# Graph attention layer, causal self-attention and a top-2 mixture of experts

A Trainium2 kernel in raw Bass, and a series of changes to it. Each change is traced through the code, then its result is given.

Phase 1 runs 32 groups of four batches through a software pipeline: `body(g, p, G, A, T)` does graph attention for group g, causal attention for a = g - 1 and the residual and routing tail for t = g - 2. SP loads, PE multiplies and transposes into eight PSUM banks, ACT and DVE evacuate them, and the Pool does normalization arithmetic, residual adds and indirect scatters of routed rows into `routed`. Phase 2 walks NT = 264 tiles of 128 routed rows through the gated expert layers, with four `xt` and `ys` slots and two slots of most other buffers, and the Pool scatters weighted rows into `parts`. A last loop adds `base_d` and the two parts for each group and stores the result. Cross-engine order comes from named semaphores; most thresholds are computed from the group or tile index, and those around the loops are constants.

## The inputs

The reference program's inputs, by name, type and shape:

~~~text
x: float32 [128, 128, 128]
adj: bool [128, 128, 128]
L0_gnn_W: float32 [128, 128]
L0_gnn_att_src: float32 [1, 4, 1, 32]
L0_gnn_att_dst: float32 [1, 4, 1, 32]
L0_ffn_ln1_w: float32 [128]
L0_ffn_ln2_w: float32 [128]
L0_ffn_wq: float32 [128, 128]
L0_ffn_wk: float32 [64, 128]
L0_ffn_wv: float32 [64, 128]
L0_ffn_wo: float32 [128, 128]
L0_ffn_router_w: float32 [8, 128]
L0_ffn_w1: float32 [8, 341, 128]
L0_ffn_w2: float32 [8, 128, 341]
L0_ffn_w3: float32 [8, 341, 128]
~~~

## The kernel

This version passes the check below. Parts that the changes do not touch are left out, as marked.

~~~python
from contextlib import ExitStack
import numpy as np
import concourse.bass as bass
from concourse import mybir
from concourse.alu_op_type import AluOpType as ALU
F32 = mybir.dt.float32
BF16 = mybir.dt.bfloat16
U8 = mybir.dt.uint8
U32 = mybir.dt.uint32
I32 = mybir.dt.int32
ACT = mybir.ActivationFunctionType
AX = mybir.AxisListType
B, L, C = 128, 128, 128
NH, HD = 4, 32
NE, HID = 8, 341
GB = 4
NG = B // GB
GW, HW = HD + 2, HD + 1
SKEW = HD - 1
HC = [(0, 128), (128, 128), (256, HID - 256)]
ROW = C + 2
REGION = B + 1
NT = 2 * B + NE
TOK = B * L
BIG = float(2.0 ** 100)
EPS_LN, EPS_RMS, EPS_TOP = 1e-5, 1e-6, 1e-9
ROUTE = 28
def tables():
# ... lines 29 to 33 left out
    cos, sin = np.tile(cos, (NH, 1)), np.tile(sin, (NH, 1))
# ... lines 35 to 47 left out
def gnn_moe_block(nc, x, adj, W, WT, att_src, att_dst, ln1, ln2, wq, wqr, wk, wkr, wv, wo, router,
                  w1, w3, w2, rope_h, ident_h, causal_h, before_h, small_h, tileno_h, out):
    ctx = ExitStack()
    with ctx:
        def sb(name, shape, dt=F32):
            return ctx.enter_context(nc.sbuf_tensor(name, shape, dt))
        def sem(name):
            return ctx.enter_context(nc.semaphore(name))
        def two(name, shape, dt=F32):
            return [sb(f"{name}{i}", shape, dt) for i in range(2)]
        def dram(name, shape):
            return nc.dram_tensor(name, shape, F32, kind="Internal").ap()
# ... lines 60 to 132 left out
        bank = [ctx.enter_context(nc.psum_tensor(f"bank{i}", [128, 512], F32)) for i in range(8)]
        g0, g1, g2, g3, a0, a1, a3, t2 = bank
        gp = [g0, g1]
        h1_p, h3_p, x_p, hs_p, y_p = [g0, g1], [g2, g3], a0, a1, [a3, t2]
        names = """ld_c ld_w prep0 prep prep_ps half_ ready wscale xl0 xl1 al0 al1
        mask st_g mv_g ve_g rstd xn xnT_ps xnT hp_ps hE P_ps t u m1 e1 pT1_ps pT1 pv1 ri1 og x1
        st_a mv_a norm_a z hN hT_ps hT proj qa qb qT ka kb kk kd kp vE s_ps m2 e2
        pT2_ps pT2 pv2 ri2 y yT_ps yT wo_ps x2 sq ve_t r3 fx fT_ps fT lg_ps route e8 onehot
        rank_ps base bst0 bst1 sc0 sc1 padst padsc table
        tab xq0 xq1 xq2 xq3 xtr xT h1 h3 htr sg hu hsT yp ys zs0 zs1 zs2 zs3
        ci0 ci1 csum cnt_ cout ost0 ost1 turn_dve turn_pool""".split()
        S = {n: sem("s_" + n) for n in names}
        block = ctx.enter_context(nc.Block())
        def heads(ps, at, n):
            a = ps[:, 0:1]
            return bass.AP(a.tensor, a.offset + at, [a.ap[0], [128 + SKEW, NH], [1, n]])
        def late(v, k):
            return not isinstance(v, int) or v >= k
        def phase1(eng, body):
            body(0, 0, True, False, False)
            body(1, 1, True, True, False)
            with eng.Fori(1, NG // 2) as i:
                g = i * 2
                body(g, 0, True, True, True)
                body(g + 1, 1, True, True, True)
            body(NG, 0, False, True, True)
            body(NG + 1, 1, False, False, True)
        NCONST = 17 + 2 * NH
        @block.sync
        def _(sp):
            loads = [(ident[:], ident_h), (tmp_f[:, 0, :], causal_h), (tmp_f[:, 1, :], before_h),
                     (small[:], small_h), (tileno[:], tileno_h), (rope[:].rearrange("p a b -> p (a b)"), rope_h),
                     (ln1c[:], ln1.rearrange("(c a) -> c a", a=1)), (ln2c[:], ln2.rearrange("(c a) -> c a", a=1)),
                     (w_oc[:], W), (wv_s[:], wv), (wo_s[:], wo), (wh[:, :, 0:HD], WT.rearrange("c (h d) -> c h d", h=NH))]
            loads += [(projw[:, i, :], s) for i, s in enumerate((wq, wqr, wk, wkr))]
            for d, s in loads:
                sp.dma_start(d, s).then_inc(S["ld_c"], 16)
            sp.wait_ge(S["prep0"], 2)
            sp.dma_start(rout[:, 0:NE], router).then_inc(S["ld_c"], 16)
            for h in range(NH):
                sp.dma_start(att[h * HD:(h + 1) * HD, h:h + 1], att_src[h]).then_inc(S["ld_c"], 16)
                sp.dma_start(att[h * HD:(h + 1) * HD, NH + h:NH + h + 1], att_dst[h]).then_inc(S["ld_c"], 16)
            assert len(loads) + 1 + 2 * NH == NCONST
            def body(g, p, G, A, T):
                if G:
                    if late(g, 2):
                        sp.wait_ge(S["x1"], 4 * (g - 1))
                        sp.wait_ge(S["mask"], g - 1)
                    sp.dma_start(xs[p][:], x[bass.ds(g * GB, GB)].rearrange("b l c -> l b c")).then_inc(S[f"xl{p}"], 16)
                    sp.dma_start(adj8[p][:], adj[bass.ds(g * GB, GB)].rearrange("b l c -> l b c")).then_inc(S[f"al{p}"], 16)
                if isinstance(g, int) and g == 0:
                    sp.dma_start(w1_s[:], w1).then_inc(S["ld_w"], 16)
                    sp.dma_start(w3_s[:], w3).then_inc(S["ld_w"], 16)
                    for c, (o, n) in enumerate(HC):
                        sp.dma_start(w2_s[0:n, :, c, :], w2[:, o:o + n, :].rearrange("e p c -> p e c")).then_inc(S["ld_w"], 16)
                    sp.wait_ge(S["ready"], 2)
                    sp.dma_start(routed[NE * REGION * L:, :].rearrange("(i p) c -> p i c", p=L),
                                 padx[:, NE:2 * NE, :]).then_inc(S["padst"], 16)
                if T:
                    t = g - 2
                    sp.wait_ge(S["base"], t + 1)
                    sp.dma_start(base_d[bass.ds(t * GB * L, GB * L), :].rearrange("(b l) c -> l b c", l=L),
                                 bs[p][:]).then_inc(S[f"bst{p}"], 16)
            phase1(sp, body)
            sp.wait_ge(S["table"], 1)
            sp.wait_ge(S["padst"], 16)
            sp.wait_ge(S["sc0"], 8 * 16 * NG // 2)
            sp.wait_ge(S["sc1"], 8 * 16 * NG // 2)
            sp.wait_ge(S["padsc"], 16 * NE)
            by_tile = routed.rearrange("(n p) c -> n p c", p=L)
            with sp.Fori(0, NT // 4) as i:
                k = i * 4
                for r in range(4):
                    tile = sp.value_load(tri[0:1, bass.ds(k + r, 1)], min_val=0, max_val=NE * REGION + NE - 1)
                    sp.wait_ge(S[f"zs{r}"], 4 * k)
                    sp.dma_start(xt[r][:], by_tile[bass.ds(tile, 1)].rearrange("a p c -> p (a c)")).then_inc(S[f"xq{r}"], 16)
            sp.wait_ge(S["bst0"], 16 * (NG // 2))
            sp.wait_ge(S["bst1"], 16 * (NG // 2))
            for r in range(4):
                sp.wait_ge(S[f"zs{r}"], 16 * NT // 4)
            srcs = [base_d.rearrange("(b l) c -> l b c", l=L)] + [
                parts[i * TOK:(i + 1) * TOK, :].rearrange("(b l) c -> l b c", l=L) for i in range(2)]
            with sp.Fori(0, NG // 2) as i:
                g = i * 2
                for p in range(2):
                    sp.wait_ge(S["cout"], g)
                    for d, s in zip(c_in[p], srcs):
                        sp.dma_start(d[:], s[:, bass.ds((g + p) * GB, GB), :]).then_inc(S[f"ci{p}"], 16)
        @block.gpsimd
        def _(pool):
            pool.memset(att[:], 0.0).then_inc(S["prep0"], 1)
            pool.memset(rout[:], 0.0).then_inc(S["prep0"], 1)
            pool.memset(half[:], -0.5).then_inc(S["half_"], 1)
            pool.memset(hE[:], 1.0).then_inc(S["ready"], 0 + 1)
            pool.memset(padx[:], 0.0).then_inc(S["prep0"], 1)
            pool.wait_ge(S["prep0"], 3)
            pool.iota(padx[:, :, C].bitcast(I32), pattern=[[L, 2 * NE]], base=2 * TOK,
                      channel_multiplier=1).then_inc(S["ready"], 1)
            pool.memset(vE[:], 1.0).then_inc(S["ready"], 1)
            pool.memset(kbd[:], 0.0).then_inc(S["ready"], 1)
            pool.wait_ge(S["half_"], 1)
            pool.wait_ge(S["ready"], 4)
            def norm_step(ins, a, n):
                ins.then_inc(S["norm_a"], 1)
                pool.wait_ge(S["norm_a"], 7 * a + n)
            def body(g, p, G, A, T):
                a, t = g - 1, g - 2
                if G:
                    if late(g, 1):
                        pool.wait_ge(S["P_ps"], 4 * g)
                    pool.wait_ge(S[f"al{p}"], (g - p) * 8 + 16)
                    pool.sem_inc(S["turn_pool"], 1)
                    pool.tensor_scalar(mask[:], adj8[p][:], BIG, -BIG, ALU.mult, ALU.add).then_inc(S["mask"], 1)
                    pool.wait_ge(S["mv_g"], 4 * g + 4)
                    if late(g, 1):
                        pool.wait_ge(S["xn"], 4 * g)
                    pool.sem_inc(S["turn_pool"], 1)
                    pool.tensor_scalar(ve_g[:], mv_g[:, :, 1], EPS_LN, None, ALU.add).then_inc(S["ve_g"], 1)
                    pool.wait_ge(S["ve_g"], g + 1)
                    pool.tensor_tensor(rstd[:], ve_g[:], half[:], ALU.pow).then_inc(S["rstd"], 1)
                if A:
                    pool.wait_ge(S["mv_a"], 4 * a + 4)
                    if late(a, 1):
                        pool.wait_ge(S["hN"], 4 * a)
                    v = mv_a[:, :, 1]
                    pool.sem_inc(S["turn_pool"], 1)
                    norm_step(pool.tensor_scalar(va[:, 0, :], v, EPS_LN, None, ALU.add), a, 1)
                    norm_step(pool.tensor_tensor(r1[:], va[:, 0, :], half[:], ALU.pow), a, 2)
                    norm_step(pool.tensor_tensor(va[:, 1, :], v, r1[:], ALU.mult), a, 3)
                    norm_step(pool.tensor_tensor(va[:, 2, :], va[:, 1, :], r1[:], ALU.mult), a, 4)
                    pool.sem_inc(S["turn_pool"], 1)
                    norm_step(pool.tensor_scalar(va[:, 3, :], va[:, 2, :], EPS_RMS, None, ALU.add), a, 5)
                    norm_step(pool.tensor_tensor(r2[:], va[:, 3, :], half[:], ALU.pow), a, 6)
                    norm_step(pool.tensor_tensor(r12[:], r1[:], r2[:], ALU.mult), a, 7)
                if T:
                    pool.wait_ge(S["sq"], 4 * t + 4)
                    pool.sem_inc(S["turn_pool"], 1)
                    pool.tensor_scalar(ve_t[:], ms[:], 1.0 / C, EPS_RMS, ALU.mult, ALU.add).then_inc(S["ve_t"], 1)
                    if late(t, 1):
                        pool.wait_ge(S["fx"], 8 * t)
                    pool.wait_ge(S["ve_t"], t + 1)
                    pool.tensor_tensor(r3[:], ve_t[:], half[:], ALU.pow).then_inc(S["r3"], 1)
                def add_x1(j):
                    pool.wait_ge(S["og"], 4 * g + j + 1)
                    if j == 0 and late(g, 2):
                        pool.wait_ge(S["hN"], 4 * (g - 1))
                        pool.wait_ge(S["base"], g - 1)
                    pool.tensor_tensor(x1[p][:, j, :], xs[p][:, j, :], og[:, j, :], ALU.add).then_inc(S["x1"], 1)
                if T:
                    pool.wait_ge(S["x2"], t + 1)
                    if late(t, 2):
                        pool.wait_ge(S[f"bst{p}"], 8 * (t - p))
                    pool.tensor_tensor(bs[p][:], x1[p][:], x2[:], ALU.add).then_inc(S["base"], 1)
                if G:
                    add_x1(0)
                    add_x1(1)
                if T:
                    pool.wait_ge(S["route"], ROUTE * t + ROUTE)
                    pool.sem_inc(S["turn_pool"], 1)
                    for k in range(2):
                        for j in range(GB):
                            i = k * GB + j
                            pool.indirect_dma_start(routed, bass.IndirectOffsetOnAxis(slot[p][:, i:i + 1], 0),
                                                    fx[k][p][:, j, :], None).then_inc(S[f"sc{p}"], 16)
                if G:
                    add_x1(2)
                    add_x1(3)
            phase1(pool, body)
            pool.wait_ge(S["tab"], 1)
            for e in range(NE):
                pool.indirect_dma_start(routed, bass.IndirectOffsetOnAxis(padi[:, e:e + 1], 0),
                                        padx[:, e, :], None).then_inc(S["padsc"], 16)
            with pool.Fori(0, NT // 4) as i:
                k = i * 4
                for r in range(4):
                    pool.wait_ge(S["ys"], k + r + 1)
                    pool.sem_inc(S["turn_pool"], 1)
                    pool.indirect_dma_start(parts, bass.IndirectOffsetOnAxis(xt[r][:, C:C + 1].bitcast(I32), 0),
                                            ys[r][:], None).then_inc(S[f"zs{r}"], 16)
        @block.scalar
        def _(act):
            def body(g, p, G, A, T):
                a, t = g - 1, g - 2
                if T:
                    act.wait_ge(S["yT_ps"], t + 1)
                    if late(t, 1):
                        act.wait_ge(S["wo_ps"], t)
                    act.activation(yT[:].rearrange("c b l -> c (b l)"), t2[:], ACT.Copy).then_inc(S["yT"], 1)
                if G:
                    act.wait_ge(S["xnT_ps"], g + 1)
                    if late(g, 1):
                        act.wait_ge(S["P_ps"], 4 * g)
                    act.activation(xnT[:].rearrange("c b l -> c (b l)"), g3[:], ACT.Copy).then_inc(S["xnT"], 1)
                if A:
                    act.wait_ge(S["hT_ps"], a + 1)
                    if late(a, 1):
                        act.wait_ge(S["proj"], 5 * a)
                    act.activation(hT[:].rearrange("c b l -> c (b l)"), a3[:], ACT.Copy).then_inc(S["hT"], 1)
                if G:
                    act.wait_ge(S["hp_ps"], g + 1)
# ... lines 333 to 335 left out
                    for i in range(2):
                        act.activation(hE[:, 2 * i:2 * i + 2, 0:NH * GW].rearrange("p b (h w) -> p b h w", w=GW)[:, :, :, 0:HD + 1],
                                       gp[i][:, 0:2 * NH * (HD + 1)].rearrange("p (b h w) -> p b h w", b=2, h=NH),
                                       ACT.Copy).then_inc(S["hE"], 1)
                if A:
                    act.wait_ge(S["proj"], 5 * a + 5)
                    if late(a, 1):
                        act.wait_ge(S["pv2"], 4 * a)
                    act.activation(vE[:, :, 0:NH * HW].rearrange("p b (h w) -> p b h w", w=HW)[:, :, :, 0:HD],
                                   a1[:].rearrange("p (b h w) -> p b h w", b=GB, h=NH), ACT.Copy).then_inc(S["vE"], 1)
                if A:
                    act.wait_ge(S["kk"], a + 1)
                    if late(a, 1):
                        act.wait_ge(S["s_ps"], 4 * a)
                    for h in (2, 3):
                        o = slice(h * HD, (h + 1) * HD)
                        act.activation(kbd[o, :, h, :], kk[o, :, :], ACT.Copy).then_inc(S["kp"], 1)
                if T:
                    act.wait_ge(S["fT_ps"], t + 1)
                    if late(t, 1):
                        act.wait_ge(S["lg_ps"], t)
                    act.activation(fT[:].rearrange("c b l -> c (b l)"), t2[:], ACT.Copy).then_inc(S["fT"], 1)
                def exp1(j):
                    act.wait_ge(S["m1"], 4 * g + j + 1)
                    if late(g, 1) or j >= 2:
                        act.wait_ge(S["pT1_ps"], 4 * g + j - 1)
                    for h in range(NH):
                        last = act.activation(p1[j % 2][:, h, :], ub[j % 2][:, h, :], ACT.Exp, bias=nm1[:, j, h:h + 1])
                    last.then_inc(S["e1"], 1)
                def exp2(j):
                    act.wait_ge(S["m2"], 4 * a + j + 1)
                    if late(a, 1) or j >= 2:
                        act.wait_ge(S["pT2_ps"], 4 * a + j - 1)
                    for h in range(NH):
                        last = act.activation(p2[j % 2][:, h, :], a0[:, h * L:(h + 1) * L], ACT.Exp, bias=nm2[:, j, h:h + 1])
                    last.then_inc(S["e2"], 1)
                def out1(j):
                    act.wait_ge(S["pT1_ps"], 4 * g + j + 1)
                    if late(g, 1) or j >= 2:
                        act.wait_ge(S["pv1"], 4 * g + j - 1)
                    act.activation(pT1[j % 2][:].rearrange("c b l -> c (b l)"), g2[:], ACT.Copy).then_inc(S["pT1"], 1)
                def out2(j):
                    act.wait_ge(S["pT2_ps"], 4 * a + j + 1)
                    if late(a, 1) or j >= 2:
                        act.wait_ge(S["pv2"], 4 * a + j - 1)
                    act.activation(pT2[j % 2][:].rearrange("c b l -> c (b l)"), a1[:], ACT.Copy).then_inc(S["pT2"], 1)
                if G:
                    exp1(0)
# ... lines 384 to 397 left out
                if isinstance(g, int) and g == 1:
                    act.wait_ge(S["ld_w"], 16 * 5)
                    act.activation(w1_s[:], w1_s[:], ACT.Copy, scale=ln2c[:]).then_inc(S["wscale"], 1)
                    act.activation(w3_s[:], w3_s[:], ACT.Copy, scale=ln2c[:]).then_inc(S["wscale"], 1)
            act.wait_ge(S["ready"], 4)
            act.wait_ge(S["prep"], 1)
            phase1(act, body)
            def gate(k, q):
                act.wait_ge(S["h1"], k + 1)
                if late(k, 2):
                    act.wait_ge(S["hu"], k - 1)
                act.activation(sg[q][:], h1_p[q][:, 0:HID], ACT.Silu).then_inc(S["sg"], 1)
            def out_h(k, q):
                act.wait_ge(S["htr"], k + 1)
                if late(k, 2):
                    act.wait_ge(S["yp"], k - 1)
                act.activation(hsT[q][:, 0:2, :].rearrange("p a b -> p (a b)"), hs_p[:, 0:256], ACT.Copy)
                act.activation(hsT[q][0:HC[2][1], 2, :], hs_p[0:HC[2][1], 256:384], ACT.Copy).then_inc(S["hsT"], 1)
            gate(0, 0)
            gate(1, 1)
            out_h(0, 0)
            with act.Fori(1, NT // 2) as i:
                k = i * 2
                for q in range(2):
                    gate(k + q, q)
                    out_h(k + q - 1, 1 - q)
            out_h(NT - 1, 1)
            with act.Fori(0, NG // 2) as i:
                g = i * 2
                for p in range(2):
                    act.wait_ge(S["cout"], g + p + 1)
                    act.dma_start(out[bass.ds((g + p) * GB, GB)].rearrange("b l c -> l b c"), c_o[p][:]).then_inc(S[f"ost{p}"], 16)
            act.wait_ge(S["ost0"], 16 * (NG // 2))
            act.wait_ge(S["ost1"], 16 * (NG // 2))
        @block.vector
        def _(dve):
# ... lines 434 to 447 left out
            dve.wait_ge(S["prep"], 1)
            dve.wait_ge(S["ready"], 4)
            def body(g, p, G, A, T):
                a, t, pa = g - 1, g - 2, 1 - p
                n_route = [0]
                def link(ins, last=True):
                    n_route[0] += 1
                    ins.then_inc(S["route"], 1)
                    if last:
                        dve.wait_ge(S["route"], ROUTE * t + n_route[0])
# ... lines 458 to 497 left out
                if T:
# ... lines 499 to 503 left out
                    dve.tensor_tensor(x2[:].rearrange("p b c -> p (b c)"), t2[:],
                                      z[p][:].rearrange("p b c -> p (b c)"), ALU.add).then_inc(S["x2"], 1)
                    dve.wait_ge(S["x2"], t + 1)
                    for j in range(GB):
                        if j or late(t, 1):
                            dve.wait_ge(S["sq"], 4 * t + j)
                        dve.tensor_tensor_reduce(out=sq[:], in0=x2[:, j, :], in1=x2[:, j, :], scale=1.0, scalar=0.0,
                                                 op0=ALU.mult, op1=ALU.add, accum_out=ms[:, j:j + 1]).then_inc(S["sq"], 1)
                if T:
                    dve.wait_ge(S["r3"], t + 1)
# ... lines 514 to 519 left out
                if A:
                    def turn(dst, src, i, n):
                        dve.wait_ge(S["proj"], 5 * a + n)
                        return dve.tensor_tensor(dst[:], src[:].rearrange("c (b l) -> c b l", b=GB),
                                                 rope[:, i, :].unsqueeze(1).broadcast_to([C, GB, L]), ALU.mult)
                    if late(a, 1):
                        dve.wait_ge(S["s_ps"], 4 * a)
                        dve.wait_ge(S["kp"], 2 * a)
                        dve.wait_ge(S["kd"], 2 * a)
                    turn(qa, a0, 0, 1).then_inc(S["qa"], 1)
                    turn(qb, a1, 1, 2).then_inc(S["qb"], 1)
                    dve.wait_ge(S["qa"], a + 1)
                    dve.wait_ge(S["qb"], a + 1)
                    dve.tensor_tensor(qT[:], qa[:], qb[:], ALU.add).then_inc(S["qT"], 1)
                    turn(ka, a3, 2, 3).then_inc(S["ka"], 1)
                    turn(kb, a0, 3, 4).then_inc(S["kb"], 1)
                    dve.wait_ge(S["ka"], a + 1)
                    dve.wait_ge(S["kb"], a + 1)
                    dve.tensor_tensor(kk[:], ka[:], kb[:], ALU.add).then_inc(S["kk"], 1)
                    dve.wait_ge(S["kk"], a + 1)
                    for h in (0, 1):
                        o = slice(h * HD, (h + 1) * HD)
                        dve.tensor_copy(kbd[o, :, h, :], kk[o, :, :]).then_inc(S["kd"], 1)
                def scores1(j):
                    dve.wait_ge(S["P_ps"], 4 * g + j + 1)
# ... lines 545 to 547 left out
                    dve.tensor_tensor(tb[:], gp[j % 2][:].rearrange("p (h l) -> p h l", h=NH),
                                      hE[:, j, 0:NH * GW].rearrange("p (h w) -> p h w", w=GW)[:, :, HD:HD + 1].broadcast_to([L, NH, L]),
                                      ALU.add).then_inc(S["t"], 1)
                    dve.wait_ge(S["t"], 4 * g + j + 1)
                    if late(g, 1) or j >= 2:
# ... lines 553 to 557 left out
                    if late(g, 1) and j == 0:
                        dve.wait_ge(S["e1"], 4 * g)
                    dve.tensor_reduce(nm1[:, j, :], u[:], AX.X, ALU.max, negate=True).then_inc(S["m1"], 1)
                def max2(j):
                    dve.wait_ge(S["s_ps"], 4 * a + j + 1)
                    if late(a, 1) and j == 0:
                        dve.wait_ge(S["e2"], 4 * a)
                    dve.tensor_reduce(nm2[:, j, :], a0[:].rearrange("p (h l) -> p h l", h=NH), AX.X, ALU.max,
                                      negate=True).then_inc(S["m2"], 1)
                def mix(j, ps, pv, ri, s_ri, dst, s_dst, one, n):
                    dve.wait_ge(S[pv], 4 * n + j + 1)
                    dve.reciprocal(ri[:, j, :], heads(ps, one, 1).rearrange("p h a -> p (h a)")).then_inc(S[s_ri], 1)
                    dve.wait_ge(S[s_ri], 4 * n + j + 1)
                    dve.tensor_tensor(dst[:, j, :].rearrange("p (h d) -> p h d", h=NH), heads(ps, 0, HD),
                                      ri[:, j, :].unsqueeze(2).broadcast_to([L, NH, HD]), ALU.mult).then_inc(S[s_dst], 1)
                def mix1(j):
                    if late(g, 1) and j == 0:
                        dve.wait_ge(S["x1"], 4 * g)
                    mix(j, g3, "pv1", ri1, "ri1", og, "og", GW - 1, g)
                def mix2(j):
                    if late(a, 2) and j == 0:
                        dve.wait_ge(S["yT_ps"], a - 1)
                    mix(j, a3, "pv2", ri2, "ri2", y[pa], "y", HD, a)
# ... lines 581 to 609 left out
                def route2():
                    dve.wait_ge(S["rank_ps"], t + 1)
                    link(dve.tensor_tensor(pos[:], t2[:, 0:GB * NE].rearrange("p (b e) -> p b e", e=NE),
                                           runc[1 - p][:].unsqueeze(1).broadcast_to([L, GB, NE]), ALU.add), False)
                    link(dve.tensor_tensor(runc[p][:], t2[:, GB * NE:(GB + 1) * NE], runc[1 - p][:], ALU.add))
                    for k in range(2):
                        link(dve.tensor_tensor(mp[:, k], oh[:, k], pos[:], ALU.mult), k == 1)
                    link(dve.tensor_reduce(slotf[:], mp[:].rearrange("p k b e -> p (k b) e"), AX.X, ALU.add))
                    link(dve.tensor_copy(slot[p][:], slotf[:]))
# ... lines 619 to 640 left out
            def link(ins):
                steps[0] += 1
                ins.then_inc(S["csum"], 1)
                dve.wait_ge(S["csum"], steps[0])
            end = runc[(NG - 1) % 2]
            link(dve.tensor_scalar(padi[:], end[:], partno, None, ALU.add))
            dve.nop().then_inc(S["tab"], 1)
            link(dve.tensor_tensor(cnt[:], end[:], region0, ALU.subtract))
            link(dve.tensor_scalar(cnti[:], cnt[:], float(L - 1), None, ALU.add))
# ... lines 650 to 666 left out
            def out_x(k, q):
                dve.wait_ge(S["xtr"], k + 1)
                if late(k, 2):
                    dve.wait_ge(S["h3"], k - 1)
                dve.tensor_copy(xT[q][:], x_p[:, 0:128]).then_inc(S["xT"], 1)
            def gated(k, q):
                dve.wait_ge(S["h3"], k + 1)
                dve.wait_ge(S["sg"], k + 1)
                if late(k, 2):
                    dve.wait_ge(S["htr"], k - 1)
                dve.tensor_tensor(hu[q][:], h3_p[q][:, 0:HID], sg[q][:], ALU.mult).then_inc(S["hu"], 1)
            def weigh(k, r, wrapped):
                dve.wait_ge(S["yp"], k + 1)
                if wrapped:
                    dve.wait_ge(S[f"zs{r}"], 4 * (k - r))
                dve.tensor_scalar(ys[r][:], y_p[r % 2][:, 0:C], xt[r][:, C + 1:C + 2], None, ALU.mult).then_inc(S["ys"], 1)
            def step(k, r, first, last):
                if not last:
                    out_x(k + 1, (r + 1) % 2)
                gated(k, r % 2)
                if not first:
                    weigh(k - 1, (r - 1) % 4, True)
            out_x(0, 0)
            for k in range(4):
                step(k, k, k == 0, False)
            with dve.Fori(1, NT // 4 - 1) as i:
                k = i * 4
                for r in range(4):
                    step(k + r, r, False, False)
            for r in range(4):
                step(NT - 4 + r, r, False, r == 3)
            weigh(NT - 1, 3, True)
            def total(g, p, later):
                dve.wait_ge(S[f"ci{p}"], 24 * (g - p) + 48)
                b_, y0, y1 = c_in[p]
                if later:
                    dve.wait_ge(S[f"ost{p}"], 8 * (g - p))
                dve.tensor_tensor(c_s[p][:], y0[:], y1[:], ALU.add).then_inc(S["cnt_"], 1)
                dve.wait_ge(S["cnt_"], g + 1)
                dve.tensor_tensor(c_o[p][:], c_s[p][:], b_[:], ALU.add).then_inc(S["cout"], 1)
            with dve.Fori(0, NG // 2) as i:
                g = i * 2
                for p in range(2):
                    total(g + p, p, True)
        @block.tensor
        def _(pe):
            pe.wait_ge(S["ld_c"], 16 * NCONST)
            pe.matmul(a0[:, 0:2 * NH], w_oc[:], att[:], start=True, stop=True).then_inc(S["prep_ps"], 1)
            pe.wait_ge(S["prep"], 1)
            pe.wait_ge(S["ready"], 4)
            def flip(ps, src, n=GB):
                for j in range(n):
                    last = pe.transpose(ps[:, j * 128:(j + 1) * 128], src[:, j, 0:128], ident[:])
                return last
            def body(g, p, G, A, T):
                a, t, pa = g - 1, g - 2, 1 - p
                if T:
# ... lines 724 to 751 left out
                if A:
# ... lines 753 to 756 left out
                    hTf = hT[:].rearrange("c b l -> c (b l)")
                    pe.matmul(a0[:], projw[:, 0, :], hTf, start=True, stop=True).then_inc(S["proj"], 1)
                    pe.matmul(a1[:], projw[:, 1, :], hTf, start=True, stop=True).then_inc(S["proj"], 1)
                    pe.matmul(a3[:], projw[:, 2, :], hTf, start=True, stop=True).then_inc(S["proj"], 1)
                    pe.wait_ge(S["qa"], a + 1)
                    pe.matmul(a0[:], projw[:, 3, :], hTf, start=True, stop=True).then_inc(S["proj"], 1)
                    pe.wait_ge(S["qb"], a + 1)
                    for j in range(GB):
                        last = pe.matmul(a1[:, j * C:(j + 1) * C], hT[:, j, :], wv_s[:], start=True, stop=True)
                    last.then_inc(S["proj"], 1)
                def term1(j):
                    pe.wait_ge(S["mask"], g + 1)
                    if j < 2:
                        pe.wait_ge(S["hE"], 2 * g + 2)
                    else:
                        pe.wait_ge(S["t"], 4 * g + j - 1)
                    ps = gp[j % 2]
                    pe.matmul(ps[:].rearrange("p (h l) -> p h l", h=NH), identb[:],
                              mask[:, j, :].unsqueeze(1).broadcast_to([L, NH, L]), start=True, stop=False)
                    for h in range(NH):
                        last = pe.matmul(ps[:, h * L:(h + 1) * L], wd[:, h, :], xnT[:, j, :], start=False, stop=h == NH - 1)
                    last.then_inc(S["P_ps"], 1)
                def score2(j):
                    if j == 0:
                        pe.wait_ge(S["qT"], a + 1)
                        pe.wait_ge(S["kd"], 2 * a + 2)
                        pe.wait_ge(S["kp"], 2 * a + 2)
                    else:
                        pe.wait_ge(S["e2"], 4 * a + j)
                    pe.matmul(a0[:].rearrange("p (h l) -> p h l", h=NH), identb[:],
                              causal[:].unsqueeze(1).broadcast_to([L, NH, L]), start=True, stop=False)
                    pe.matmul(a0[:], qT[:, j, :], kbd[:, j].rearrange("c h l -> c (h l)"), start=False, stop=True).then_inc(S["s_ps"], 1)
                def probs1(j):
                    pe.wait_ge(S["e1"], 4 * g + j + 1)
                    if late(g, 1) or j:
                        pe.wait_ge(S["pT1"], 4 * g + j)
                    flip(g2, p1[j % 2]).then_inc(S["pT1_ps"], 1)
                def probs2(j):
                    pe.wait_ge(S["e2"], 4 * a + j + 1)
                    if j:
                        pe.wait_ge(S["pT2"], 4 * a + j)
                    else:
                        pe.wait_ge(S["vE"], a + 1)
                    flip(a1, p2[j % 2]).then_inc(S["pT2_ps"], 1)
                def values1(j):
                    pe.wait_ge(S["pT1"], 4 * g + j + 1)
                    if j:
                        pe.wait_ge(S["og"], 4 * g + j)
                    for h in range(NH):
                        o = h * (GW - SKEW)
                        last = pe.matmul(g3[:, h * 128:(h + 1) * 128], pT1[j % 2][:, h, :], hE[:, j, o:o + 128], start=True, stop=True)
                    last.then_inc(S["pv1"], 1)
                def values2(j):
                    pe.wait_ge(S["pT2"], 4 * a + j + 1)
                    if j:
                        pe.wait_ge(S["y"], 4 * a + j)
                    else:
                        pe.wait_ge(S["ka"], a + 1)
                    for h in range(NH):
                        o = h * (HW - SKEW)
                        last = pe.matmul(a3[:, h * 128:(h + 1) * 128], pT2[j % 2][:, h, :], vE[:, j, o:o + 128], start=True, stop=True)
                    last.then_inc(S["pv2"], 1)
# ... lines 819 to 857 left out
            def turn_x(k, r):
                pe.wait_ge(S[f"xq{r}"], 4 * (k - r) + 16)
                if late(k, 1):
                    pe.wait_ge(S["xT"], k)
                pe.transpose(x_p[:, 0:128], xt[r][:, 0:C], ident[:]).then_inc(S["xtr"], 1)
            def up(w, ps, k, q, e, s, used):
                if late(k, 2):
                    pe.wait_ge(S[used], k - 1)
                pe.matmul(ps[q][:, 0:HID], xT[q][:], w[:, bass.ds(e, 1), :].rearrange("c a n -> c (a n)"),
                          start=True, stop=True).then_inc(S[s], 1)
            def turn_h(k, q):
                pe.wait_ge(S["hu"], k + 1)
                if late(k, 1):
                    pe.wait_ge(S["hsT"], k)
                for c, (o, n) in enumerate(HC):
                    last = pe.transpose(hs_p[0:n, c * 128:(c + 1) * 128], hu[q][:, o:o + n], ident[:])
                last.then_inc(S["htr"], 1)
            def down(k, q, e):
                pe.wait_ge(S["hsT"], k + 1)
                if late(k, 2):
                    pe.wait_ge(S["ys"], k - 1)
                for c, (o, n) in enumerate(HC):
                    last = pe.matmul(y_p[q][:, 0:C], hsT[q][0:n, c, :], w2_s[0:n, bass.ds(e, 1), c, :].rearrange("p a c -> p (a c)"),
                                     start=c == 0, stop=c == 2)
                last.then_inc(S["yp"], 1)
            def expert(k):
                return pe.value_load(exi[0:1, bass.ds(k, 1)], min_val=0, max_val=NE - 1)
            def step(k, r, first, last):
                e = expert(k)
                q = r % 2
                if not last:
                    turn_x(k + 1, (r + 1) % 4)
                pe.wait_ge(S["xT"], k + 1)
                up(w1_s, h1_p, k, q, e, "h1", "sg")
                if not first:
                    turn_h(k - 1, 1 - q)
                up(w3_s, h3_p, k, q, e, "h3", "hu")
                if not first:
                    down(k - 1, 1 - q, expert(k - 1))
# ... lines 897 to 907 left out
def kernel(**inputs):
# ... lines 909 to 911 left out
    tb = tables()
    wqh = a["ffn_wq"].reshape(NH, HD, C)
    wkh = np.repeat(a["ffn_wk"].reshape(NH // 2, HD, C), 2, 0)
    wvh = np.repeat(a["ffn_wv"].reshape(NH // 2, HD, C), 2, 0)
    def turned(w):
        return np.concatenate([w[:, HD // 2:], w[:, :HD // 2]], 1)
    def cols(w):
        return w.reshape(C, C).T
    arrays = {
        "x": a["x"], "adj": a["adj"], "W": a["gnn_W"], "WT": a["gnn_W"].T,
        "att_src": a["gnn_att_src"].reshape(NH, HD, 1), "att_dst": a["gnn_att_dst"].reshape(NH, HD, 1),
        "ln1": a["ffn_ln1_w"], "ln2": a["ffn_ln2_w"], "wq": cols(wqh), "wqr": cols(turned(wqh)),
        "wk": cols(wkh), "wkr": cols(turned(wkh)), "wv": cols(wvh), "wo": a["ffn_wo"].T, "router": a["ffn_router_w"].T,
        "w1": a["ffn_w1"].transpose(2, 0, 1), "w3": a["ffn_w3"].transpose(2, 0, 1), "w2": a["ffn_w2"].transpose(0, 2, 1),
        "rope_h": tb["rope"], "ident_h": tb["ident"], "causal_h": tb["causal"], "before_h": tb["before"],
        "small_h": tb["small"], "tileno_h": tb["tileno"],
    }
    arrays = {"in_" + k: np.ascontiguousarray(v) for k, v in arrays.items()}
    nc = bacc.Bacc("TRN2", target_bir_lowering=False, num_devices=1)
    args = [nc.dram_tensor(k, v.shape, mybir.dt.from_np(v.dtype), kind="ExternalInput").ap() for k, v in arrays.items()]
    out = nc.dram_tensor("out_0", (B, L, C), F32, kind="ExternalOutput").ap()
# ... lines 933 to 936 left out
~~~

## The check

Each version is built for the chip and then run in the instruction-level simulator with its race detector on. The run must end, and the outputs must be finite and agree with the reference within bounds. A version can fail by a data race (a PSUM bank conflict among them), a semaphore race, a deadlock, NaN or inf, wrong values, a read of memory that it has not written, or a refusal by the build. The simulator fills memory that was never written with NaN and refuses most reads of bytes that still belong to an earlier tile.

## Change 1, to the kernel above

~~~diff
--- before.py
+++ after.py
@@ -139,7 +139,7 @@
         st_a mv_a norm_a z hN hT_ps hT proj qa qb qT ka kb kk kd kp vE s_ps m2 e2
         pT2_ps pT2 pv2 ri2 y yT_ps yT wo_ps x2 sq ve_t r3 fx fT_ps fT lg_ps route e8 onehot
         rank_ps base bst0 bst1 sc0 sc1 padst padsc table
-        tab xq0 xq1 xq2 xq3 xtr xT h1 h3 htr sg hu hsT yp ys zs0 zs1 zs2 zs3
+        tab xq0 xq1 xq2 xq3 xtr xT h1 h3 htr sg hu hsA hsD yp ys zs0 zs1 zs2 zs3
         ci0 ci1 csum cnt_ cout ost0 ost1 turn_dve turn_pool""".split()
         S = {n: sem("s_" + n) for n in names}
         block = ctx.enter_context(nc.Block())
@@ -411,8 +411,7 @@
                 act.wait_ge(S["htr"], k + 1)
                 if late(k, 2):
                     act.wait_ge(S["yp"], k - 1)
-                act.activation(hsT[q][:, 0:2, :].rearrange("p a b -> p (a b)"), hs_p[:, 0:256], ACT.Copy)
-                act.activation(hsT[q][0:HC[2][1], 2, :], hs_p[0:HC[2][1], 256:384], ACT.Copy).then_inc(S["hsT"], 1)
+                act.activation(hsT[q][:, 0:2, :].rearrange("p a b -> p (a b)"), hs_p[:, 0:256], ACT.Copy).then_inc(S["hsA"], 1)
             gate(0, 0)
             gate(1, 1)
             out_h(0, 0)
@@ -675,6 +674,12 @@
                 if late(k, 2):
                     dve.wait_ge(S["htr"], k - 1)
                 dve.tensor_tensor(hu[q][:], h3_p[q][:, 0:HID], sg[q][:], ALU.mult).then_inc(S["hu"], 1)
+            def out_h(k, q):
+                o, n = HC[2]
+                dve.wait_ge(S["htr"], k + 1)
+                if late(k, 2):
+                    dve.wait_ge(S["yp"], k - 1)
+                dve.tensor_copy(hsT[q][0:n, 2, :], hs_p[0:n, 256:384]).then_inc(S["hsD"], 1)
             def weigh(k, r, wrapped):
                 dve.wait_ge(S["yp"], k + 1)
                 if wrapped:
@@ -683,6 +688,8 @@
             def step(k, r, first, last):
                 if not last:
                     out_x(k + 1, (r + 1) % 2)
+                if not first:
+                    out_h(k - 1, (r + 1) % 2)
                 gated(k, r % 2)
                 if not first:
                     weigh(k - 1, (r - 1) % 4, True)
@@ -695,6 +702,7 @@
                     step(k + r, r, False, False)
             for r in range(4):
                 step(NT - 4 + r, r, False, r == 3)
+            out_h(NT - 1, 1)
             weigh(NT - 1, 3, True)
             def total(g, p, later):
                 dve.wait_ge(S[f"ci{p}"], 24 * (g - p) + 48)
@@ -868,12 +876,14 @@
             def turn_h(k, q):
                 pe.wait_ge(S["hu"], k + 1)
                 if late(k, 1):
-                    pe.wait_ge(S["hsT"], k)
+                    pe.wait_ge(S["hsA"], k)
+                    pe.wait_ge(S["hsD"], k)
                 for c, (o, n) in enumerate(HC):
                     last = pe.transpose(hs_p[0:n, c * 128:(c + 1) * 128], hu[q][:, o:o + n], ident[:])
                 last.then_inc(S["htr"], 1)
             def down(k, q, e):
-                pe.wait_ge(S["hsT"], k + 1)
+                pe.wait_ge(S["hsA"], k + 1)
+                pe.wait_ge(S["hsD"], k + 1)
                 if late(k, 2):
                     pe.wait_ge(S["ys"], k - 1)
                 for c, (o, n) in enumerate(HC):
@@ -918,7 +928,7 @@
     def cols(w):
         return w.reshape(C, C).T
     arrays = {
-        "x": a["x"], "adj": a["adj"], "W": a["gnn_W"], "WT": a["gnn_W"].T,
+        "x": a["x"], "adj": a["adj"].view(np.uint8), "W": a["gnn_W"], "WT": a["gnn_W"].T,
         "att_src": a["gnn_att_src"].reshape(NH, HD, 1), "att_dst": a["gnn_att_dst"].reshape(NH, HD, 1),
         "ln1": a["ffn_ln1_w"], "ln2": a["ffn_ln2_w"], "wq": cols(wqh), "wqr": cols(turned(wqh)),
         "wk": cols(wkh), "wkr": cols(turned(wkh)), "wv": cols(wvh), "wo": a["ffn_wo"].T, "router": a["ffn_router_w"].T,
~~~

The copy of the third chunk of hsT moves from ACT to DVE, semaphore hsT splits into hsA and hsD, and adj is passed as a uint8 view. Two things are to be checked: whether the ACT and DVE reads of the PSUM bank hs_p are kept from running at the same time, and whether out_h ahead of gated on DVE waits only for work that can finish without that gated.

On ACT, `out_h(0, 0)` waits for htr >= 1 and reads `hs_p[:, 0:256]` on 128 partitions. On DVE, `step` with k = 1 calls `out_h(0, 0)`, which waits for the same htr >= 1 and reads `hs_p[0:n, 256:384]` with n = 85. hs_p is the single bank a1. The one increment of `turn_h(0, 0)` releases both engines, and neither waits for hsA or hsD; only PE does. The columns differ, but partitions 0-84 are in both reads. The Trainium skill, page "PSUM — Partial Sum Buffer", forbids two engines in one bank and 32-partition quadrant at once, reads included. Three quadrants are shared and nothing orders the reads.

In DVE step k, `out_h` for tile k - 1 needs `turn_h` of that tile. That waits for hu >= k, given by `gated` in step k - 1, and for hsA and hsD >= k - 1, given by copies of tile k - 2. None of these needs `gated` of tile k, so no circle forms. The unordered reads of hs_p already break the first tile.

Verdict: it fails with a data race.

Result: the version failed with a data race.

~~~text
PsumBankConflict: PSUM bank conflict (core 0): Activation READ(bank5) and the earlier DVE READ(bank5) both use PSUM bank 5, partitions 0-31, and nothing orders them: the earlier instruction is DVE instruction #3674 and engine Activation is only synchronized with DVE instructions through #3672. Two engines may not access one 2048-byte PSUM bank within the same 32-partition quadrant at the same time, reads included and whether or not their bytes overlap (here partitions 0-84 on DVE and 0-127 on Activation): the bank is one single-ported RAM per partition and the hardware does not arbitrate. On trn2 the NEFF runs to completion and NRT reports TRAINIUM_NC_ERROR_TYPE_PSUM_COLLISION (NRT_EXEC_COMPLETED_WITH_ERR, code 1004), a colliding read can return corrupted data and a colliding Activation or DVE write is mostly dropped; measured for every pairing of a PE write, an Activation read or write and a DVE read or write in one block, clean across quadrants and across banks. Order the two with a semaphore wait, or put them on different banks. (neuron-cc's scheduler fences such pairs, in a pass concourse does not run; Tile serializes the accesses to each PSUM bank.)
[cut]
~~~

## Change 2, to the kernel above

~~~diff
--- before.py
+++ after.py
@@ -200,12 +200,16 @@
             sp.wait_ge(S["sc1"], 8 * 16 * NG // 2)
             sp.wait_ge(S["padsc"], 16 * NE)
             by_tile = routed.rearrange("(n p) c -> n p c", p=L)
-            with sp.Fori(0, NT // 4) as i:
-                k = i * 4
+            def load_tile(k, r):
+                tile = sp.value_load(tri[0:1, bass.ds(k + r, 1)], min_val=0, max_val=NE * REGION + NE - 1)
+                if late(k, 4):
+                    sp.wait_ge(S[f"zs{r}"], 4 * k)
+                sp.dma_start(xt[r][:], by_tile[bass.ds(tile, 1)].rearrange("a p c -> p (a c)")).then_inc(S[f"xq{r}"], 16)
+            for r in range(4):
+                load_tile(0, r)
+            with sp.Fori(1, NT // 4) as i:
                 for r in range(4):
-                    tile = sp.value_load(tri[0:1, bass.ds(k + r, 1)], min_val=0, max_val=NE * REGION + NE - 1)
-                    sp.wait_ge(S[f"zs{r}"], 4 * k)
-                    sp.dma_start(xt[r][:], by_tile[bass.ds(tile, 1)].rearrange("a p c -> p (a c)")).then_inc(S[f"xq{r}"], 16)
+                    load_tile(i * 4, r)
             sp.wait_ge(S["bst0"], 16 * (NG // 2))
             sp.wait_ge(S["bst1"], 16 * (NG // 2))
             for r in range(4):
~~~

The first four tile loads on the sync queue are taken out of the loop into calls of load_tile that carry no zs wait, and the loop starts at 1. Two things are to be checked: whether xt[r] is free to be filled by load_tile(0, r) without a wait, and whether zs{r} >= 4 * k in the loop still covers the last scatter that used xt[r].

In the loop being replaced, the first trip has k = 0 and waits for zs{r} >= 0, which any semaphore value meets. `load_tile(0, r)` makes `late(0, 4)` false and drops only that wait. The four calls still stand behind the SP waits for table, padst, sc0, sc1 and padsc, and each fills a different xt[r]. No earlier phase 2 tile has used those slots.

In the loop, `i * 4` is not an integer, so `late` is true and the threshold is 4 * k = 16 * i. Each scatter adds 16 to zs{r}, so 16 * i means that scatters of trips 0 to i - 1 have finished on slot r. The scatter is the last user of xt[r]: it waits for ys, `weigh` reads the weight column before raising ys, and `weigh` waits for yp, which lies behind the PE transpose of that tile. Loads number 4 + 65 * 4 = 264 = NT, so xq{r} still reaches `4 * (k - r) + 16` for each tile, and the closing threshold of 16 * 66 on zs{r} is unchanged.

Verdict: it passes the check.

Result: the version passed the check.

## Change 3, to the kernel above

~~~diff
--- before.py
+++ after.py
@@ -212,12 +212,16 @@
                 sp.wait_ge(S[f"zs{r}"], 16 * NT // 4)
             srcs = [base_d.rearrange("(b l) c -> l b c", l=L)] + [
                 parts[i * TOK:(i + 1) * TOK, :].rearrange("(b l) c -> l b c", l=L) for i in range(2)]
-            with sp.Fori(0, NG // 2) as i:
-                g = i * 2
+            def load_parts(g, p):
+                if late(g, 2):
+                    sp.wait_ge(S["cout"], g - 1)
+                for d, s in zip(c_in[p], srcs):
+                    sp.dma_start(d[:], s[:, bass.ds(g * GB, GB), :]).then_inc(S[f"ci{p}"], 16)
+            load_parts(0, 0)
+            load_parts(1, 1)
+            with sp.Fori(1, NG // 2) as i:
                 for p in range(2):
-                    sp.wait_ge(S["cout"], g)
-                    for d, s in zip(c_in[p], srcs):
-                        sp.dma_start(d[:], s[:, bass.ds((g + p) * GB, GB), :]).then_inc(S[f"ci{p}"], 16)
+                    load_parts(i * 2 + p, p)
         @block.gpsimd
         def _(pool):
             pool.memset(att[:], 0.0).then_inc(S["prep0"], 1)
~~~

The final loads into c_in move into load_parts, with groups 0 and 1 issued before the loop and the cout threshold computed per group as g - 1. Two things are to be checked: whether cout >= g - 1 means total has finished reading c_in[p] for group g - 2, and whether the ci{p} thresholds in total still match the loads issued on each slot.

`total` runs on DVE in group order. It adds y0 and y1 into c_s[p], waits for cnt_ >= g + 1, adds b_ and raises cout by 1 on that second add. When cout reaches g - 1, `total` for group g - 2 has completed both adds, so all three buffers of c_in[p] have been read; g and g - 2 share a slot. Group g - 1 uses the other slot and need not be finished. For groups 0 and 1 `late(g, 2)` is false, and the dropped wait was for cout >= 0.

Each `load_parts` issues three DMAs of +16 on ci{p}, 48 per group. `total` waits for 24 * (g - p) + 48; with g - p = 2 * i that is 48 * (i + 1), the loads of i + 1 groups on the slot. The Trainium skill, page "DMA: Bandwidth & Descriptors", warns that a later DMA can fill an earlier one's count. Here the next group's loads on ci{p} are issued only after cout shows the earlier ones consumed. Two calls plus 15 * 2 make 32 groups, which is NG.

Verdict: it passes the check.

Result: the version passed the check.

## Change 4, to the kernel above

~~~diff
--- before.py
+++ after.py
@@ -255,23 +255,27 @@
                     if late(a, 1):
                         pool.wait_ge(S["hN"], 4 * a)
                     v = mv_a[:, :, 1]
-                    pool.sem_inc(S["turn_pool"], 1)
                     norm_step(pool.tensor_scalar(va[:, 0, :], v, EPS_LN, None, ALU.add), a, 1)
                     norm_step(pool.tensor_tensor(r1[:], va[:, 0, :], half[:], ALU.pow), a, 2)
                     norm_step(pool.tensor_tensor(va[:, 1, :], v, r1[:], ALU.mult), a, 3)
                     norm_step(pool.tensor_tensor(va[:, 2, :], va[:, 1, :], r1[:], ALU.mult), a, 4)
-                    pool.sem_inc(S["turn_pool"], 1)
                     norm_step(pool.tensor_scalar(va[:, 3, :], va[:, 2, :], EPS_RMS, None, ALU.add), a, 5)
                     norm_step(pool.tensor_tensor(r2[:], va[:, 3, :], half[:], ALU.pow), a, 6)
                     norm_step(pool.tensor_tensor(r12[:], r1[:], r2[:], ALU.mult), a, 7)
                 if T:
                     pool.wait_ge(S["sq"], 4 * t + 4)
-                    pool.sem_inc(S["turn_pool"], 1)
                     pool.tensor_scalar(ve_t[:], ms[:], 1.0 / C, EPS_RMS, ALU.mult, ALU.add).then_inc(S["ve_t"], 1)
                     if late(t, 1):
                         pool.wait_ge(S["fx"], 8 * t)
                     pool.wait_ge(S["ve_t"], t + 1)
                     pool.tensor_tensor(r3[:], ve_t[:], half[:], ALU.pow).then_inc(S["r3"], 1)
+                if A:
+                    pool.wait_ge(S["kb"], a + 1)
+                    if late(a, 1):
+                        pool.wait_ge(S["s_ps"], 4 * a)
+                    for h in (2, 3):
+                        o = slice(h * HD, (h + 1) * HD)
+                        pool.tensor_tensor(kbd[o, :, h, :], ka[o, :, :], kb[o, :, :], ALU.add).then_inc(S["kp"], 1)
                 def add_x1(j):
                     pool.wait_ge(S["og"], 4 * g + j + 1)
                     if j == 0 and late(g, 2):
~~~

Three turn_pool increments are removed from the Pool's body, and a Pool add of ka and kb into kbd for heads 2 and 3, counted on kp, is added. Two things are to be checked: whether all writes of those kbd blocks are ordered and covered by kp >= 2 * a + 2 in score2, and whether ka and kb are complete and unchanged while the Pool reads them.

In group a, DVE raises kb, then adds ka and kb into kk and raises kk. The Pool waits for kb >= a + 1 and writes `kbd[o, :, h, :]` for h = 2 and 3, partitions 64-95 and 96-127. ACT still waits for kk >= a + 1 and writes the same two blocks with `act.activation(kbd[o, :, h, :], kk[o, :, :], ACT.Copy)`. DVE produces kk without waiting for the Pool, and neither writer waits for the other. In group 0 the ACT copy of head 2 is therefore a second write of a block whose Pool write nothing has ordered before it.

kp now rises by 4 per group, while `score2` waits for 2 * a + 2. In group 1 that is 4, which group 0 alone supplies. The unordered pair of kbd writes stands in group 0 and is met first.

Verdict: it fails with a data race.

Result: the version failed with a data race.

~~~text
RaceCondition: Single-core race (core 0)
WRITE(kbd) without proper synchronization with prior op WRITE(kbd) which is Pool instruction #31, but this WRITE is only synchronized with Pool instructions through #30.
Prior Instruction I-344 :  PL TensorTensor wait:S[s_kb]>=1 out=[dt.float32@kbd_set+131328:[[2048, 32], [512, 4], [1, 128]]] in=[dt.float32@ka_set+32768:[[512, 32], [1, 512]], dt.float32@kb_set+32768:[[512, 32], [1, 512]]] op=AluOpType.add  update:S[s_kp]++1
Current Instruction I-799 : ACT Activation wait:S[s_kk]>=1 out=[dt.float32@kbd_set+131328:[[2048, 32], [512, 4], [1, 128]]] in=[dt.float32@kk_set+32768:[[512, 32], [1, 512]], 0, 1, 0] func=ActivationFunctionType.Copy  update:S[s_kp]++1
~~~

## Change 5, on top of change 3

~~~diff
--- before.py
+++ after.py
@@ -151,7 +151,9 @@
         def phase1(eng, body):
             body(0, 0, True, False, False)
             body(1, 1, True, True, False)
-            with eng.Fori(1, NG // 2) as i:
+            body(2, 0, True, True, True)
+            body(3, 1, True, True, True)
+            with eng.Fori(2, NG // 2) as i:
                 g = i * 2
                 body(g, 0, True, True, True)
                 body(g + 1, 1, True, True, True)
@@ -200,12 +202,16 @@
             sp.wait_ge(S["sc1"], 8 * 16 * NG // 2)
             sp.wait_ge(S["padsc"], 16 * NE)
             by_tile = routed.rearrange("(n p) c -> n p c", p=L)
-            with sp.Fori(0, NT // 4) as i:
-                k = i * 4
+            def load_tile(k, r):
+                tile = sp.value_load(tri[0:1, bass.ds(k + r, 1)], min_val=0, max_val=NE * REGION + NE - 1)
+                if late(k, 4):
+                    sp.wait_ge(S[f"zs{r}"], 4 * k)
+                sp.dma_start(xt[r][:], by_tile[bass.ds(tile, 1)].rearrange("a p c -> p (a c)")).then_inc(S[f"xq{r}"], 16)
+            for r in range(4):
+                load_tile(0, r)
+            with sp.Fori(1, NT // 4) as i:
                 for r in range(4):
-                    tile = sp.value_load(tri[0:1, bass.ds(k + r, 1)], min_val=0, max_val=NE * REGION + NE - 1)
-                    sp.wait_ge(S[f"zs{r}"], 4 * k)
-                    sp.dma_start(xt[r][:], by_tile[bass.ds(tile, 1)].rearrange("a p c -> p (a c)")).then_inc(S[f"xq{r}"], 16)
+                    load_tile(i * 4, r)
             sp.wait_ge(S["bst0"], 16 * (NG // 2))
             sp.wait_ge(S["bst1"], 16 * (NG // 2))
             for r in range(4):
@@ -679,9 +685,9 @@
                 if late(k, 2):
                     dve.wait_ge(S["htr"], k - 1)
                 dve.tensor_tensor(hu[q][:], h3_p[q][:, 0:HID], sg[q][:], ALU.mult).then_inc(S["hu"], 1)
-            def weigh(k, r, wrapped):
+            def weigh(k, r):
                 dve.wait_ge(S["yp"], k + 1)
-                if wrapped:
+                if late(k, 4):
                     dve.wait_ge(S[f"zs{r}"], 4 * (k - r))
                 dve.tensor_scalar(ys[r][:], y_p[r % 2][:, 0:C], xt[r][:, C + 1:C + 2], None, ALU.mult).then_inc(S["ys"], 1)
             def step(k, r, first, last):
@@ -689,29 +695,30 @@
                     out_x(k + 1, (r + 1) % 2)
                 gated(k, r % 2)
                 if not first:
-                    weigh(k - 1, (r - 1) % 4, True)
+                    weigh(k - 1, (r - 1) % 4)
             out_x(0, 0)
-            for k in range(4):
-                step(k, k, k == 0, False)
-            with dve.Fori(1, NT // 4 - 1) as i:
+            for k in range(8):
+                step(k, k % 4, k == 0, False)
+            with dve.Fori(2, NT // 4 - 1) as i:
                 k = i * 4
                 for r in range(4):
                     step(k + r, r, False, False)
             for r in range(4):
                 step(NT - 4 + r, r, False, r == 3)
-            weigh(NT - 1, 3, True)
-            def total(g, p, later):
+            weigh(NT - 1, 3)
+            def total(g, p):
                 dve.wait_ge(S[f"ci{p}"], 24 * (g - p) + 48)
                 b_, y0, y1 = c_in[p]
-                if later:
+                if late(g, 2):
                     dve.wait_ge(S[f"ost{p}"], 8 * (g - p))
                 dve.tensor_tensor(c_s[p][:], y0[:], y1[:], ALU.add).then_inc(S["cnt_"], 1)
                 dve.wait_ge(S["cnt_"], g + 1)
                 dve.tensor_tensor(c_o[p][:], c_s[p][:], b_[:], ALU.add).then_inc(S["cout"], 1)
-            with dve.Fori(0, NG // 2) as i:
-                g = i * 2
+            total(0, 0)
+            total(1, 1)
+            with dve.Fori(1, NG // 2) as i:
                 for p in range(2):
-                    total(g + p, p, True)
+                    total(i * 2 + p, p)
         @block.tensor
         def _(pe):
             pe.wait_ge(S["ld_c"], 16 * NCONST)
~~~

Groups 2 and 3 of phase1, the first tile loads, four more DVE steps and the first two totals are unrolled, and late() decides the waits in weigh and total. Two things are to be checked: whether every wait that late() drops for an integer index was already satisfied, and whether weigh still waits on zs{r} before each rewrite of a ys[r] in use.

`late` drops a wait only for an integer below its bound. The new integer groups are g = 2 and 3, so a = 1, 2 and t = 0, 1. Printed waits dropped for t = 0 are wo_ps >= t, fx >= 8 * t, lg_ps >= t and sq >= 4 * t + j at j = 0: all zero. bst{p} >= 8 * (t - p) is zero for t = 0, p = 0 and for t = 1, p = 1. For a = 1, yT_ps >= a - 1 is zero. `load_tile(0, r)` drops zs{r} >= 0, and `total` for groups 0 and 1 drops ost{p} >= 0. The loops then start at groups 4 and 5, tile 4 and group 2, so no index is skipped.

`weigh` for tiles 0 to 3 drops zs{r} >= 4 * (k - r) = 0, each ys[r] being new. From tile 4 the wait stands: tile 4 needs zs0 >= 16, the one earlier scatter of ys[0]. The steps cover 0-7, 8-259 and 260-263. `weigh(NT - 1, 3)` waits for zs3 >= 1040, which is 65 scatters of 16, so every reuse is covered.

Verdict: it passes the check.

Result: the version passed the check.

## Change 6, to the kernel above

~~~diff
--- before.py
+++ after.py
@@ -272,6 +272,13 @@
                         pool.wait_ge(S["fx"], 8 * t)
                     pool.wait_ge(S["ve_t"], t + 1)
                     pool.tensor_tensor(r3[:], ve_t[:], half[:], ALU.pow).then_inc(S["r3"], 1)
+                if A:
+                    pool.wait_ge(S["kb"], a + 1)
+                    if late(a, 1):
+                        pool.wait_ge(S["s_ps"], 4 * a)
+                    for h in (2, 3):
+                        o = slice(h * HD, (h + 1) * HD)
+                        pool.tensor_tensor(kbd[o, :, h, :], ka[o, :, :], kb[o, :, :], ALU.add).then_inc(S["kp"], 1)
                 def add_x1(j):
                     pool.wait_ge(S["og"], 4 * g + j + 1)
                     if j == 0 and late(g, 2):
@@ -288,7 +295,6 @@
                     add_x1(1)
                 if T:
                     pool.wait_ge(S["route"], ROUTE * t + ROUTE)
-                    pool.sem_inc(S["turn_pool"], 1)
                     for k in range(2):
                         for j in range(GB):
                             i = k * GB + j
@@ -306,7 +312,6 @@
                 k = i * 4
                 for r in range(4):
                     pool.wait_ge(S["ys"], k + r + 1)
-                    pool.sem_inc(S["turn_pool"], 1)
                     pool.indirect_dma_start(parts, bass.IndirectOffsetOnAxis(xt[r][:, C:C + 1].bitcast(I32), 0),
                                             ys[r][:], None).then_inc(S[f"zs{r}"], 16)
         @block.scalar
~~~

A Pool add of ka and kb into kbd for heads 2 and 3, counted on kp, is added, and the turn_pool increments before both indirect DMAs are removed. Two things are to be checked: whether both indirect_dma_start sites stay correctly held by route and ys, and whether all writes of those kbd blocks are ordered and covered by kp >= 2 * a + 2 in score2.

The first scatter keeps `pool.wait_ge(S["route"], ROUTE * t + ROUTE)`, 28 counts per group, and `link(dve.tensor_copy(slot[p][:], slotf[:]))` counts the slot write there. The second keeps ys >= k + r + 1, and `weigh` raises ys once per tile on the write of ys[r]. The removed `sem_inc` lines waited for nothing, and no printed `wait_ge` names turn_pool. Both scatters stay held.

For kbd there are now two writers of heads 2 and 3, partitions 64-95 and 96-127. The Pool writes behind kb >= a + 1; ACT keeps its copies of kk behind kk >= a + 1. DVE raises kb, computes kk and raises it with no wait on the Pool. In group 0, then, ACT's copy of head 2 and the Pool's add into the same block have no order.

The count is a second fault. kp gains 4 per group, so in group 1 the threshold 2 * a + 2 = 4 is already met by group 0. The two unordered writes race in group 0.

Verdict: it fails with a data race.

Result: the version failed with a data race.

~~~text
RaceCondition: Single-core race (core 0)
WRITE(kbd) without proper synchronization with prior op WRITE(kbd) which is Pool instruction #31, but this WRITE is only synchronized with Pool instructions through #30.
Prior Instruction I-346 :  PL TensorTensor wait:S[s_kb]>=1 out=[dt.float32@kbd_set+131328:[[2048, 32], [512, 4], [1, 128]]] in=[dt.float32@ka_set+32768:[[512, 32], [1, 512]], dt.float32@kb_set+32768:[[512, 32], [1, 512]]] op=AluOpType.add  update:S[s_kp]++1
Current Instruction I-803 : ACT Activation wait:S[s_kk]>=1 out=[dt.float32@kbd_set+131328:[[2048, 32], [512, 4], [1, 128]]] in=[dt.float32@kk_set+32768:[[512, 32], [1, 512]], 0, 1, 0] func=ActivationFunctionType.Copy  update:S[s_kp]++1
~~~
